# A change to a kernel

A Trainium2 kernel in raw Bass. Each change is traced through the code before it is run; then its result is given, and at the end why.

## The inputs

From the reference program:

~~~python
kernel_name = 'mk_gnn_resnorm_d4_gnn_r8_4e34e4'
~~~

The reference program's inputs, by name, type and shape:

~~~text
x: float32 [6250, 128]
src: int32 [106250]
dst: int32 [106250]
edge_type_2: int32 [106250]
edge_weight: float32 [106250]
L0_gnn_W1: float32 [128, 128]
L0_gnn_b1: float32 [128]
L0_gnn_W2: float32 [128, 128]
L0_gnn_b2: float32 [128]
L0_gnn_eps: float32 []
L0_gnn_gamma: float32 [128]
L0_gnn_beta: float32 [128]
L1_gnn_Wl0: float32 [128, 256]
L1_gnn_bl0: float32 [256]
L1_gnn_Wr0: float32 [128, 256]
L1_gnn_Wl1: float32 [256, 128]
L1_gnn_bl1: float32 [128]
L1_gnn_Wr1: float32 [256, 128]
L1_gnn_scale0: float32 []
L1_gnn_scale1: float32 []
L2_gnn_Wm: float32 [257, 128]
L2_gnn_bm: float32 [128]
L2_gnn_W1: float32 [256, 128]
L2_gnn_b1: float32 [128]
L2_gnn_W2: float32 [128, 128]
L2_gnn_b2: float32 [128]
L3_gnn_W_data: float32 [128, 128]
L3_gnn_b_data: float32 [128]
L3_gnn_W_control: float32 [128, 128]
L3_gnn_b_control: float32 [128]
L3_gnn_W_self: float32 [128, 128]
L3_gnn_b_self: float32 [128]
~~~

## The kernel

This version passes the check below. Parts that the changes do not touch are left out, as marked.

~~~python
from contextlib import ExitStack
import numpy as np
import concourse.bass as bass
from concourse import mybir
F32 = mybir.dt.float32
BF16 = mybir.dt.bfloat16
I32 = mybir.dt.int32
AX_X = mybir.AxisListType.X
ALU = mybir.AluOpType
ACT = mybir.ActivationFunctionType
P = 128
H = 128
H2 = 256
N = 6250
E = 106250
NT = -(-N // P)
NP = NT * P
N_ET = -(-E // P)
STEPS = N_ET + NT - 1
SC = -(-STEPS // P)
ROWS = SC * P
LAG = NT - 1
RING = 64
SLOT = 264
UP = 136
AHEAD = RING - LAG
GROUPS = (4,) * 11 + (3, 1, 1)
START = [sum(GROUPS[:g]) for g in range(len(GROUPS) + 1)]
NG = len(GROUPS)
GMAX = max(GROUPS)
OH_BATCH = 4
OH_RING = 3 * OH_BATCH
REGS = 8
# ... lines 34 to 39 left out
CH = 4
NCH = -(-N_ET // CH)
TURN, BACK = 2, 3
# ... lines 43 to 73 left out
REC_STEP, REC = 4, 64
WIN_EDGES = REC - REC_STEP + 1
PAIRS = NP // 4
SETS = 2 * -(-PAIRS // P)
# ... lines 78 to 93 left out
WSETS = SPANS + SETS
HALF_SETS = WSETS // 2
WINDOW_CHUNKS = ((0, HALF_SETS - SPANS), (HALF_SETS - SPANS, SETS))
# ... lines 97 to 102 stand in the diff
BATCH = 6
LEAD, REST = 4, 2
FIRST_STEPS = {"l3": SPAN + BATCH}
class Count:
    def __init__(self, sem):
        self.sem, self.n = sem, 0
    def up(self):
        self.n += 1
        return 1
# ... lines 112 to 131 left out
def region(buf, g, width, half=0):
    words = GMAX * H2 // (2 if g >= NG - 2 else 1)
    at0 = (words if g == NG - 1 else 0) + half * words // 2
# ... lines 135 to 164 left out
    order = [step for _, step in steps[:FIRST_STEPS.get(layer, 0)]]
# ... lines 166 to 171 left out
def dense_schedule(layer):
    stages, order = REGULAR[layer], product_order(layer)
    done = {j: n for n, (kind, j, q) in enumerate(order) if q == (SPAN if kind == "rows" else POS) - 1}
    late = [START[NG - 2], START[NG - 1]]
# ... lines 176 to 204 left out
def chunk_tiles(c):
    return range(c * CH, min((c + 1) * CH, N_ET))
class Plan:
    def __init__(self, k, layer, regular):
        self.k, self.layer, self.regular = k, layer, regular
# ... lines 210 to 217 left out
        self.before = LAYERS[:LAYERS.index(layer)]
# ... lines 219 to 224 left out
    def sem(self, stage):
        return self.k.sem(f"stage_{stage}")
# ... lines 227 to 237 left out
        if self.regular and layer in DENSE:
# ... lines 239 to 242 left out
    def landed(self, i):
        n = self.slots(self.layer)[0]
        slot = i % n
        earlier = sum(len(range(slot, self.slots(x)[1], self.slots(x)[0])) for x in self.before if slot < self.slots(x)[0])
        return self.k.gathered[slot], 16 * (earlier + i // n + 1)
# ... lines 248 to 265 left out
    T = k.nc.tensor
# ... lines 267 to 276 left out
def wait_landed(k, p, s):
    if s == 0 or p.newest(s) != p.newest(s - 1):
        k.nc.tensor.wait_ge(*p.landed(p.newest(s)))
def vector_one_hots(k, p, s, locs):
    V, n = k.nc.vector, min(OH_BATCH, STEPS - s)
# ... lines 282 to 285 left out
def vector_add(k, p, s, cols, n_banks):
    V = k.nc.vector
# ... lines 288 to 293 left out
    dst = k.ACC[:, bass.ds(V.snap(k.ve_regs[s % REGS], min_val=0, max_val=(NT - 1) * SLOT), cols)]
    V.tensor_tensor(dst, dst, place(s, k.bank[:n_banks], cols), ALU.add).then_inc(p.added, 1)
# ... lines 296 to 302 left out
def gpsimd_gathers(k, p, table, width, start):
    G = k.nc.gpsimd
    for i in range(start, N_ET):
        if i >= RING:
            G.wait_ge(p.product, p.last_step_of(i - RING) + 1)
        if i >= AHEAD:
            G.wait_ge(*p.landed(i - AHEAD))
        gather(k, p, i, table, width)
def gather(k, p, i, table, width, at=0):
    k.nc.gpsimd.indirect_dma_start(
        k.RG3[:, i % RING, at:at + width], None, table,
        bass.IndirectOffsetOnAxis(ap=k.SRC[:, i:i + 1], axis=0)).then_inc(p.landed(i)[0], 16)
def turn(k, g, src, width, banks, sem):
# ... lines 316 to 322 left out
def copy_out(k, g, dst, width, banks, sem):
    for b, lo in enumerate(range(0, GROUPS[g] * width, 512)):
# ... lines 325 to 327 left out
def copy_aux(k, g, banks, sem, dst=None):
    dst = k.AUX3[:, gslice(g), :] if dst is None else dst
# ... lines 330 to 344 left out
def vector_stats(k, p, g, src, stage):
    V, at0 = k.nc.vector, GMAX // 2 if g == NG - 1 else 0
    for q, j in enumerate(gtiles(g)):
        V.bn_stats(k.ST[:, at0 + q, :], src(j)).then_inc(k.order.sem, k.order.up())
# ... lines 349 to 356 left out
    V = k.nc.vector
# ... lines 358 to 365 left out
def scalar_squares(k, p, g, which, src, width, stage):
    A, n = k.nc.scalar, k.junk
    if k.squared:
        A.wait_ge(*k.squared)
    at0 = n.n
    for q, j in enumerate(gtiles(g)):
        if q >= 4:
            A.wait_ge(n.sem, at0 + q - 3)
# ... lines 374 to 386 left out
    V, o = k.nc.vector, k.order
# ... lines 388 to 393 left out
    V, o = k.nc.vector, k.order
# ... lines 395 to 404 left out
def store(k, p, what, g, dst, src, e=None):
# ... lines 406 to 408 left out
    e.dma_start(dst, src).then_inc(p.stored(what, g)[0], 16)
def tensor_l0(k, p):
    T = k.nc.tensor
    def node(stage, g):
# ... lines 413 to 417 left out
        elif stage == "first":
            T.wait_ge(*p.at("copy", g))
# ... lines 420 to 434 left out
    V, o = k.nc.vector, k.order
# ... lines 436 to 489 left out
    A = k.nc.scalar
# ... lines 491 to 529 left out
def tensor_l1a(k, p):
    T = k.nc.tensor
    def node(stage, g):
# ... lines 533 to 535 left out
        elif stage == "first":
            T.wait_ge(*p.at("copy", g))
# ... lines 538 to 557 left out
    V = k.nc.vector
# ... lines 559 to 609 left out
    A = k.nc.scalar
# ... lines 611 to 653 left out
    S = k.nc.sync
# ... lines 655 to 661 left out
def tensor_l1b(k, p):
    T = k.nc.tensor
    def node(stage, g):
# ... lines 665 to 667 left out
        elif stage == "first":
            T.wait_ge(*p.at("copy", g))
# ... lines 670 to 684 left out
    V = k.nc.vector
# ... lines 686 to 738 left out
    A = k.nc.scalar
# ... lines 740 to 774 left out
    S = k.nc.sync
# ... lines 776 to 785 left out
    rows = wide(region(k.HT, g, H2), H2)
    return ((rows[:, :, 0:H], k.ACCB3[:, gslice(g), 0:3 * H]),
            (rows[:, :, H:H2], wide(region(k.ZT, g, 3 * H // 2).bitcast(BF16), 3 * H)))
def store_messages(k, p, g, e):
    e.wait_ge(*p.at("lo", g))
    for n, (_, pieces) in enumerate(message_pieces(k, g)):
        store(k, p, ("l3", "l3b")[n], g, k.pieces["l3"].rearrange("(t p k) c -> k p t c", p=P, k=2)[n][:, gslice(g), :], pieces, e)
def tensor_l2(k, p):
    T = k.nc.tensor
    def node(stage, g):
# ... lines 796 to 798 left out
        elif stage == "first":
            T.wait_ge(*p.at("copy", g))
# ... lines 801 to 815 left out
    def newest_ready(s):
        if s == 0 or p.newest(s) // CH != p.newest(s - 1) // CH:
            T.wait_ge(k.sem("l2_back_copied"), p.newest(s) // CH + 1)
    def steps(which):
        for s in which:
            tensor_step(k, p, s, H + 1, 2, newest_ready)
# ... lines 822 to 832 stand in the diff
    for c in range(NCH):
        steps(k.slots[c][0])
        steps(k.slots[c][1])
# ... lines 836 to 841 left out
        for q in range(len(chunk_tiles(c))):
            t = T.transpose(k.bank[BACK][:, q * P:(q + 1) * P], k.SCAN[c % 2][:, q * P:(q + 1) * P], k.IDENT)
# ... lines 844 to 848 left out
def vector_l2(k, p):
    V, o = k.nc.vector, k.order
    def node(stage, g):
# ... lines 852 to 881 left out
        elif stage == "rest":
            V.wait_ge(*p.at("hi", g))
            for b, (rows, pieces) in enumerate(message_pieces(k, g)):
                t = V.tensor_tensor(rows, rows, pieces[:, :, 0:H], ALU.subtract)
            t.then_inc(p.sem(stage), 1)
        elif stage == "lo":
            V.wait_ge(*p.at("mid", g))
            for b, (rows, pieces) in enumerate(message_pieces(k, g)):
                t = V.tensor_tensor(pieces[:, :, 2 * H:3 * H], rows, pieces[:, :, H:2 * H], ALU.subtract)
            t.then_inc(p.sem(stage), 1)
    def steps(which):
        for s in which:
            vector_step(k, p, s, k.LOCEND, H + 1, 2)
# ... lines 895 to 901 stand in the diff
                                   ALU.add).then_inc(k.sem("l2_message"), 1)
    V.memset(k.ACC3[:, :, H:H + 1], 0.0).then_inc(k.sem("l2_acc_set"), 1)
    V.memset(k.RG3[:, :, H:H + 1], 1.0).then_inc(k.sem("l2_ones_set"), 1)
    for i in range(2 * CH):
        message(i)
    V.wait_ge(k.sem("l2_acc_set"), 1)
# ... lines 908 to 914 stand in the diff
            V.wait_ge(k.sem("l2_scanned"), c)
        V.tensor_tensor_scan(k.SCAN[c % 2][:, 0:n], k.MASK[:, c % 2, 0:n], k.bank[TURN][:, 0:n],
                             k.SCAN[(c - 1) % 2][:, 511:512] if c else -BIG, ALU.min,
                             ALU.max).then_inc(k.sem("l2_scanned"), 1)
        message((c + 2) * CH)
        steps(k.slots[c][0])
        message((c + 2) * CH + 1)
        steps(k.slots[c][1])
        message((c + 2) * CH + 2)
        steps(k.slots[c][2])
        message((c + 2) * CH + 3)
# ... lines 926 to 931 left out
def scalar_l2(k, p):
    A = k.nc.scalar
    def node(stage, g):
# ... lines 935 to 939 left out
        elif stage == "relu":
# ... lines 941 to 943 left out
            if before_group(g) >= 0 and p.regular:
                A.wait_ge(*p.at("lo", before_group(g)))
# ... lines 946 to 955 left out
        elif stage in ("hi", "mid"):
            A.wait_ge(*p.at("table" if stage == "hi" else "rest", g))
# ... lines 958 to 966 left out
    for c in range(NCH):
# ... lines 968 to 970 left out
        n, slot = len(chunk_tiles(c)), c * CH % RING
        A.wait_ge(k.sem("l2_back"), c + 1)
        if c * CH + CH > AHEAD:
            A.wait_ge(p.product, c * CH + CH - AHEAD)
        A.copy(k.RG3[:, slot:slot + n, 0:H], wide(k.bank[BACK][:, 0:n * P], P)).then_inc(k.sem("l2_back_copied"), 1)
        steps(k.slots[c][3])
    steps(k.slots[NCH][0])
    for stage, g in p.tail:
        node(stage, g)
        if stage == "lo":
            store_messages(k, p, g, A)
# ... lines 982 to 990 stand in the diff
    S = k.nc.sync
    def steps(which):
# ... lines 993 to 995 left out
    def node(stage, g):
        if stage == "table" and not p.regular:
            S.wait_ge(*p.at("table", g))
            store(k, p, "l3", g, table_rows(k.tab["l3"], g, 2), wide(region(k.HT, g, H2), H2))
        elif stage == "lo" and (stage, g) not in p.tail:
            store_messages(k, p, g, S)
    def load_mask(c):
        if c >= 2:
# ... lines 1004 to 1009 stand in the diff
        S.dma_start(k.SRCG[:], k.span3_dram).then_inc(k.sem("load_nodes"), 16)
    for c in range(NCH):
        if c + 2 < NCH:
            load_mask(c + 2)
        for which in k.slots[c]:
            steps(which)
    steps(k.slots[NCH][0])
    if not p.regular:
        for i in range(N_ET - AHEAD, N_ET):
            S.wait_ge(*p.landed(i))
# ... lines 1020 to 1035 left out
    T = k.nc.tensor
# ... lines 1037 to 1043 left out
    V = k.nc.vector
# ... lines 1045 to 1074 left out
    A = k.nc.scalar
# ... lines 1076 to 1090 left out
    S = k.nc.sync
# ... lines 1092 to 1107 left out
PIECE_CHUNKS = [(t, min(t + 4, NT)) for t in range(0, NT, 4)]
EARLY_PIECES = 7
def tensor_spans(k):
    T = k.nc.tensor
# ... lines 1112 to 1117 left out
    T, (first, last) = k.nc.tensor, TURNS[n]
# ... lines 1119 to 1127 left out
    V, o, n = k.nc.vector, k.order, len(MANY) * SPAN
# ... lines 1129 to 1143 left out
def vector_keys(k, n):
    V, o, (a, b) = k.nc.vector, k.order, WINDOW_CHUNKS[n]
    m = (b - a) * REC
    dst, src = k.RECW[n][:, :, 0:REC], k.RECW[n][:, :, REC:2 * REC]
# ... lines 1148 to 1154 left out
    V.tensor_scalar(low7, src, P - 1, None, ALU.bitwise_and).then_inc(k.sem("win_split"), 1)
# ... lines 1156 to 1158 left out
def scalar_cast(k, n):
    A, (a, b) = k.nc.scalar, WINDOW_CHUNKS[n]
    A.wait_ge(k.sem("win_split"), n + 1)
    A.copy(k.WTYP[:, a:b, :], wide(k.WTYPE[:, 0:(b - a) * REC], REC))
    A.copy(k.WSRC[:, a:b, :], wide(k.WLOW[:, 0:(b - a) * REC], REC)).then_inc(k.sem("win_cast"), 1)
def scalar_turned_table(k, n, which, bank):
    A, (first, last) = k.nc.scalar, TURNS[n]
    m, table = min(last * P, PAIRS) - first * P, (k.KT, k.ST16, k.KT1)[which]
    A.wait_ge(k.sem("win_turned"), 3 * n + which + 1)
    A.copy(table[:, first * P:first * P + m, :], bank[:, 0:m].unsqueeze(2).to_broadcast([P, m, 2])).then_inc(k.sem("win_copied"), 1)
def vector_piece(k, i):
    V, (a, b) = k.nc.vector, PIECE_CHUNKS[i]
    V.wait_ge(k.sem("x_hi"), i + 1)
    if i >= 3:
        V.wait_ge(k.sem("x_lo"), i - 2)
    V.tensor_tensor(k.R1[i % 3][:, 0:b - a, :], k.X[:, a:b, :], k.XP0[:, a:b, 0, :], ALU.subtract).then_inc(k.sem("x_rest"), 1)
def vector_last_piece(k, i):
    V, (a, b) = k.nc.vector, PIECE_CHUNKS[i]
    V.wait_ge(k.sem("x_mid"), i + 1)
    V.tensor_tensor(k.XP0[:, a:b, 2, :], k.R1[i % 3][:, 0:b - a, :], k.XP0[:, a:b, 1, :], ALU.subtract).then_inc(k.sem("x_lo"), 1)
# ... lines 1179 to 1184 left out
def scalar_middle_piece(k, i):
    A, (a, b) = k.nc.scalar, PIECE_CHUNKS[i]
    A.wait_ge(k.sem("x_rest"), i + 1)
    A.copy(k.XP0[:, a:b, 1, :], k.R1[i % 3][:, 0:b - a, :]).then_inc(k.sem("x_mid"), 1)
# ... lines 1189 to 1210 left out
    T, i = k.nc.tensor, p.from_matrix.index(j)
# ... lines 1212 to 1223 left out
        for n, (counts, rows) in enumerate(terms):
# ... lines 1225 to 1231 left out
def tensor_rows(k, p, j, t, own):
    T, i = k.nc.tensor, p.from_rows.index(j)
    s, width, bank = SPAN * i + t, H2 if p.layer == "l1b" else H, rows_bank(k, p, j)
# ... lines 1235 to 1248 left out
    T.wait_ge(*p.landed(s))
# ... lines 1250 to 1252 left out
    V, (i, t) = k.nc.vector, divmod(b * BATCH, SPAN)
# ... lines 1254 to 1266 left out
def gpsimd_rows(k, p, between=None):
    G, n = k.nc.gpsimd, SLOTS[p.layer]
    for i, j in enumerate(p.from_rows):
        for t in range(SPAN):
# ... lines 1271 to 1273 left out
            if s >= n:
                G.wait_ge(*p.stepped(s - n + 1))
            G.indirect_dma_start(k.rows[p.layer][s % n], None, k.pieces[p.layer],
                                 bass.IndirectOffsetOnAxis(ap=k.SRCG[:, at:at + 1], axis=0)).then_inc(p.landed(s)[0], 16)
# ... lines 1278 to 1289 left out
def store_pieces(k, p, g, table, pieces, what, e=None):
    (e or k.nc.sync).wait_ge(*p.at("lo", g))
    store(k, p, what, g, table_rows(table, g), pieces[:, gslice(g), :, :].rearrange("p t k c -> p t (k c)"), e)
def row_pieces_hi(k, p, g, dst, src, stage):
    k.nc.scalar.copy(dst, src).then_inc(p.sem(stage), 1)
def row_pieces_rest(k, p, g, dst, src, piece, stage):
    k.nc.vector.tensor_tensor(dst, src, piece, ALU.subtract).then_inc(p.sem(stage), 1)
def tensor_counts(k, i, u):
    T, unit, half = k.nc.tensor, UNITS * i + u, 2 * i + u // 4
# ... lines 1299 to 1308 left out
def dense_tensor_l0(k, p):
    T = k.nc.tensor
    def node(stage, g):
# ... lines 1312 to 1318 left out
        elif stage == "first":
            T.wait_ge(*p.at("copy", g))
# ... lines 1321 to 1340 left out
    for which in range(3):
# ... lines 1342 to 1345 left out
    T.wait_ge(k.sem("x_lo"), len(PIECE_CHUNKS))
# ... lines 1347 to 1366 left out
def dense_vector_l0(k, p):
    V, o = k.nc.vector, k.order
# ... lines 1369 to 1392 left out
    def places_out(late):
        V.wait_ge(k.sem("l0_places_turned"), 1 + late)
# ... lines 1395 to 1401 left out
    def sum_up(j):
        g, row = group_of(j), gbuf_row(k, 0, H)(j)
        V.wait_ge(*tile_done(p, j))
        if first_of_group(p, j) and g >= 2:
            V.wait_ge(*p.at("lo", buffer_before(g)))
            V.wait_ge(*p.at("mid", buffer_before(g)))
# ... lines 1408 to 1410 left out
    def node(stage, g):
# ... lines 1412 to 1451 left out
        elif stage == "rest":
            V.wait_ge(*p.at("hi", g))
            row_pieces_rest(k, p, g, aux, gbuf(k, g, 0, H), k.XB[:, gslice(g), 0, :], stage)
        elif stage == "lo":
            V.wait_ge(*p.at("mid", g))
# ... lines 1457 to 1493 left out
def dense_scalar_l0(k, p):
    A = k.nc.scalar
# ... lines 1496 to 1505 left out
    def node(stage, g):
# ... lines 1507 to 1509 left out
        elif stage == "relu":
            A.wait_ge(*p.at("first", g))
            if before_group(g) < 0:
                A.wait_ge(k.sem("park"), 16 * 3)
# ... lines 1514 to 1532 left out
        elif stage == "hi":
            A.wait_ge(*p.at("table", g))
            A.wait_ge(k.sem("store_x_pieces"), 16 * (len(PIECE_CHUNKS) + 2))
# ... lines 1536 to 1541 left out
    for i, (a, b) in enumerate(PIECE_CHUNKS):
        A.copy(k.XP0[:, a:b, 0, :], k.X[:, a:b, :]).then_inc(k.sem("x_hi"), 1)
# ... lines 1544 to 1549 left out
    for which in range(3):
# ... lines 1551 to 1553 left out
    A.wait_ge(k.sem("park"), 16 * 2)
# ... lines 1555 to 1569 left out
def dense_gpsimd_l0(k, p):
    G = k.nc.gpsimd
    def step_rows():
        G.wait_ge(*k.prepared("mask"))
# ... lines 1574 to 1578 left out
    G.wait_ge(k.sem("span_copied"), 1)
    G.wait_ge(k.sem("store_x_pieces"), 16 * len(PIECE_CHUNKS))
    gpsimd_rows(k, p, step_rows)
def dense_sync_l0(k, p):
    S = k.nc.sync
    S.wait_ge(*k.prepared("bases"))
    for n in range(2):
        S.dma_start(k.bases_dram[n].rearrange("(c p) -> c p", p=P), k.BROW2[:, n * P:(n + 1) * P]).then_inc(k.sem("park"), 16)
    S.wait_ge(k.sem("span_copied"), 2)
    S.dma_start(k.span3_dram, k.SPANT).then_inc(k.sem("load_spans"), 16)
    for i, (a, b) in enumerate(PIECE_CHUNKS):
        S.wait_ge(k.sem("x_lo"), i + 1)
        S.dma_start(k.pieces["l0"].rearrange("(t p) c -> p t c", p=P)[:, a:b, :],
                    k.XP0[:, a:b, :, :].rearrange("p t k c -> p t (k c)")).then_inc(k.sem("store_x_pieces"), 16)
    def prepared(n):
        if n == max(TURN_AT) + 2:
            S.wait_ge(k.sem("win_copied"), 3 * len(TURNS))
            S.dma_start(k.keys_dram[0], k.KT1.rearrange("p c d -> p (c d)")).then_inc(k.sem("store_x_pieces"), 16)
            S.dma_start(k.keys_dram[1], k.ST16.rearrange("p c d -> p (c d)")).then_inc(k.sem("store_x_pieces"), 16)
        if n == PLACES_AT + 8:
            S.wait_ge(k.sem("l0_places_copied"), 2)
            S.dma_start(k.loc_dram, k.LATER_NXT).then_inc(k.sem("park"), 16)
# ... lines 1601 to 1620 left out
def dense_tensor_l1a(k, p):
    T = k.nc.tensor
    def node(stage, g):
# ... lines 1624 to 1632 left out
        elif stage == "first":
            T.wait_ge(*p.at("copy", g))
# ... lines 1635 to 1644 left out
    for n, (kind, j, q) in enumerate(p.order):
# ... lines 1646 to 1648 left out
            tensor_sums(k, p, j, q, lambda i, s: [(slab(k, "l1a", i), k.XB[:, s, :, :].rearrange("p k c -> p (k c)"))])
        for stage, g in p.due.get(n, ()):
            node(stage, g)
# ... lines 1652 to 1658 stand in the diff
        if first_of_group(p, j) and g >= 2:
            V.wait_ge(*p.at("lo", buffer_before(g)))
        V.tensor_reduce(gbuf_row(k, 0, H)(j), sums_of(k, p, j), AX_X, ALU.add).then_inc(p.summed, 1)
    def node(stage, g):
# ... lines 1663 to 1696 left out
        elif stage == "rest":
            V.wait_ge(*p.at("hi", g))
# ... lines 1699 to 1706 left out
                                    wide(k.bank[low(g)[b]][:, 0:n * H], H), spread(k.bl1, n, H), ALU.add)
            t.then_inc(p.sem(stage), 1)
# ... lines 1709 to 1717 stand in the diff
        for stage, g in p.due.get(n, ()):
            node(stage, g)
    for stage, g in p.tail:
        node(stage, g)
def dense_scalar_l1a(k, p):
    A = k.nc.scalar
    def node(stage, g):
# ... lines 1725 to 1755 left out
        elif stage == "hi":
# ... lines 1757 to 1759 left out
            A.wait_ge(*p.at("hturn", g))
            copy_out(k, g, k.ZT, H2, banks_of(g), p.sem(stage))
# ... lines 1762 to 1768 stand in the diff
        node(stage, g)
        if stage == "lo":
# ... lines 1771 to 1774 left out
def dense_sync_l1a(k, p):
    S, ahead = k.nc.sync, len(k.slabs["l1a"])
    def node(stage, g):
# ... lines 1778 to 1780 left out
        elif stage == "lo":
            store_pieces(k, p, g, k.pieces["l1b"], k.XP1, "pieces1")
    def reload(i, h):
        if i + ahead < len(COUNTED):
# ... lines 1785 to 1791 stand in the diff
        if kind == "matrix" and q == 0 and j != COUNTED[0]:
            reload(COUNTED.index(j) - 1, 1)
# ... lines 1794 to 1800 left out
    for stage, g in p.tail:
        if stage != "lo":
            node(stage, g)
def tensor_typed_counts(k, i, u):
    T, unit, quarter = k.nc.tensor, UNITS * i + u, 4 * i + u // 2
# ... lines 1806 to 1816 left out
def dense_tensor_l1b(k, p):
    T = k.nc.tensor
    def node(stage, g):
# ... lines 1820 to 1824 left out
        elif stage == "first":
            T.wait_ge(*p.at("copy", g))
# ... lines 1827 to 1849 left out
    V = k.nc.vector
# ... lines 1851 to 1855 left out
        bank = rows_bank(k, p, j) if j in p.from_rows else k.bank[p.from_matrix.index(j) % N_SUMS]
# ... lines 1857 to 1910 left out
        for n, (dst, values, numbers) in enumerate(((k.TKEY, KEYS, k.IOTAB1), (k.TSRC, P, k.IOTAB))):
# ... lines 1912 to 1937 left out
    A = k.nc.scalar
# ... lines 1939 to 1983 left out
def dense_sync_l1b(k, p):
    S, ahead = k.nc.sync, len(k.slabs["l1b"])
# ... lines 1986 to 1990 left out
    def load_nodes(g):
        S.wait_ge(*p.stored("nodes", g))
        S.dma_start(k.ACC3[:, gslice(g), 0:H], k.nodes_dram[:, gslice(g), 0:H]).then_inc(k.sem("load_nodes"), 16)
        S.dma_start(k.AUX3[:, gslice(g), :], k.nodes_dram[:, gslice(g), H:H2]).then_inc(k.sem("load_nodes"), 16)
# ... lines 1995 to 2030 left out
    early = [g for stage, g in sum(p.due.values(), []) if stage == "table"]
    S.wait_ge(p.product, 2 * len(p.from_matrix))
# ... lines 2033 to 2039 stand in the diff
    for g in early:
# ... lines 2041 to 2047 stand in the diff
            load_nodes(g)
def load_messages(k, p, g):
    S = k.nc.sync
    S.wait_ge(*p.stored("l3", g))
    S.wait_ge(*p.stored("l3b", g))
    S.dma_start(k.YP[:, gslice(g), :], k.pieces["l3"].rearrange("(t p k) c -> p t (k c)", p=P, k=2)[:, gslice(g), :]).then_inc(
        k.sem("park"), 16)
def load_typed_slab(k, p, i, h):
    if i < len(TYPED):
        a, b = ((0, HALF), (HALF, NT))[h]
        for buf, dram in ((k.slabs["l3"], k.counts_dram[TYPED[i]]), (k.slabs1, k.typed_dram[i])):
            k.nc.sync.dma_start(buf[i % 2][:, a:b, :].rearrange("p s d -> p (s d)"),
                                dram[:, a * P:b * P]).then_inc(slab_landed(k, p, i, h)[0], 16)
# ... lines 2061 to 2064 left out
def dense_tensor_l3(k, p):
    T = k.nc.tensor
    def node(stage, g):
# ... lines 2068 to 2071 left out
        elif stage == "first":
            T.wait_ge(*p.at("copy", g))
            products(k, g, lambda q: blocks(k.ZT, g, q), [k.wst[:]], H, high(g), p.sem(stage))
    for n, (kind, j, q) in enumerate(p.order):
        if kind == "rows":
# ... lines 2077 to 2083 stand in the diff
            node(stage, g)
    for stage, g in p.tail:
        node(stage, g)
def dense_vector_l3(k, p):
    V, o = k.nc.vector, k.order
    def first_type(i, h):
# ... lines 2090 to 2094 left out
        t = V.tensor_tensor(both, both, k.slabs1[i % 2][:, a:b, :], ALU.subtract)
# ... lines 2096 to 2139 left out
def dense_scalar_l3(k, p):
    A = k.nc.scalar
    def node(stage, g):
        if stage == "copy":
# ... lines 2144 to 2151 left out
    for n in range(len(p.order)):
        for stage, g in p.due.get(n, ()):
            node(stage, g)
# ... lines 2155 to 2161 stand in the diff
    def output(g):
        S.wait_ge(*p.at("normalise", g))
        full = min(START[g + 1], N // P)
# ... lines 2165 to 2192 left out
def prep_gpsimd(k, a):
    G = k.nc.gpsimd
    G.wait_ge(k.load_dst.sem, k.load_dst.n)
    G.tensor_copy(k.IDB, k.IDENT)
    G.tensor_copy(k.IOTAB, k.IOTA)
    G.tensor_scalar(k.IOTAB1, k.IOTA, float(P), None, ALU.add).then_inc(k.sem("prep_numbers"), 1)
    G.wait_ge(*k.prepared("tile_index"))
    G.indirect_dma_start(k.BROWS, None, a["dst_rows"],
                         bass.IndirectOffsetOnAxis(ap=k.TKI, axis=0)).then_inc(k.sem("gather_boundary_rows"), 16)
    G.wait_ge(k.sem("win_starts"), 1)
# ... lines 2203 to 2205 left out
    for n, (first, last) in enumerate(WINDOW_CHUNKS):
        G.wait_ge(k.sem("win_starts"), n + 1)
# ... lines 2208 to 2211 left out
def prep_tensor(k, a):
    T = k.nc.tensor
# ... lines 2214 to 2239 left out
    T.transpose(k.bank[7][0:SC, 3 * P:4 * P], k.SLF[:, SC:2 * SC], k.IDENT).then_inc(k.prepared("slots_turned")[0], 1)
def prep_vector(k, a):
    V, o, col, TK, BK = k.nc.vector, k.prep_order, k.col, k.TK, k.BK
# ... lines 2243 to 2252 left out
        rows = k.PS[:, 0:HALF_SETS // 3, 0:3 * (P + 1)].rearrange("p b (s e) -> p b s e", e=P + 1)
# ... lines 2254 to 2285 left out
    V.tensor_tensor(k.APART, k.ZT[:, 0:ROWS].bitcast(I32), k.HT[:, 0:ROWS].bitcast(I32), ALU.subtract).then_inc(o.sem, o.up())
# ... lines 2287 to 2299 left out
    V.tensor_scalar(col(2600, P), k.BROWF, k.BOUND, None, ALU.is_lt, ALU.add, accum_out=k.CNT).then_inc(o.sem, o.up())
# ... lines 2301 to 2330 left out
    V.tensor_tensor(DIFF, ROWF[:, 0:NT], ROWF[:, P:P + NT], ALU.subtract).then_inc(o.sem, o.up())
# ... lines 2332 to 2335 left out
    V.tensor_tensor(DIFF, DIFF, NSTEP, ALU.subtract).then_inc(o.sem, o.up())
# ... lines 2337 to 2343 left out
        V.tensor_tensor_reduce(out=col(4800 + 64 * c, NT), in0=GE, in1=DIFF, scale=1.0, scalar=0.0, op0=ALU.mult,
                               op1=ALU.add, accum_out=ISUM[:, c:c + 1]).then_inc(o.sem, o.up())
# ... lines 2346 to 2364 left out
    V.tensor_scalar(k.APART, k.APART, 2.0, None, ALU.is_lt, ALU.add, accum_out=k.BAD[:, 2:3])
# ... lines 2366 to 2374 left out
    V.tensor_scalar(SLI, k.ISI, RING - 1, None, ALU.bitwise_and).then_inc(o.sem, o.up())
# ... lines 2376 to 2385 left out
def prep_sync(k, a):
    S = k.nc.sync
    def load(count, dst, src):
        S.dma_start(dst, src).then_inc(count.sem, 16)
# ... lines 2390 to 2396 left out
    rows = lambda v: v.rearrange("p (c e) -> p c e", e=P)
# ... lines 2398 to 2424 left out
def places_gpsimd(k):
    G = k.nc.gpsimd
    G.wait_ge(*k.prepared("bases"))
    for c in range(SC):
        for rows, src in ((k.DCUR, k.dst_table), (k.DNXT, k.next_rows)):
# ... lines 2430 to 2433 left out
    T = k.nc.tensor
# ... lines 2435 to 2441 left out
def places_vector(k):
    V, o = k.nc.vector, k.order
# ... lines 2444 to 2457 left out
    for n, dst in enumerate((k.LOC, k.LOCEND)):
        for h in range(2):
            c0, c1 = (0, 4) if h == 0 else (4, SC)
            V.wait_ge(k.sem("prep_places_turned"), 2 * n + h + 1)
            V.tensor_copy(dst[:, c0 * P:c1 * P], k.bank[2 * n + h][:, 0:(c1 - c0) * P]).then_inc(k.sem("prep_tables"), 1)
def places_sync(k):
    S = k.nc.sync
    S.wait_ge(*k.prepared("bases"))
    for dst, src in ((k.SRC, k.src_cols), (k.TYPE, k.type_cols), (k.WEIGHT, k.weight_cols), *k.late_weights):
        S.dma_start(dst, src).then_inc(k.load_src.sem, 16)
# ... lines 2468 to 2473 left out
SRC_A, SRC_B, SLAB = NT * 384, 4 * NT * 64, NT * 64
PARK = SRC_A + SRC_B + 2 * 4 * H2
# ... lines 2476 to 2485 left out
def build(nc, a, out):
    ctx = ExitStack()
    with ctx:
# ... lines 2489 to 2491 left out
        def sem(name):
            if name not in named:
                named[name] = scope[-1].enter_context(nc.semaphore(name))
            return named[name]
# ... lines 2496 to 2501 left out
        def dram(name, shape, dt=F32):
            return nc.dram_tensor(name, shape, dt, kind="Internal").ap()
        k.sem = sem
        k.prepared = prepared
        k.X = sb("x_nodes", [P, NT, H])
        k.ARENA = sb("arena", [P, ARENA])
        k.RING = sb("ring_of_rows", [P, RING_WORDS])
        k.SRC, k.WEIGHT = k.RING[:, 0:N_ET].bitcast(I32), k.RING[:, N_ET:2 * N_ET]
        k.SCAN = [k.RING[:, 2 * N_ET + n * 512:2 * N_ET + (n + 1) * 512] for n in range(2)]
        k.SRCG, k.DLG = sb("span_sources", [P, len(MANY) * SPAN], I32), sb("span_targets", [P, len(MANY) * SPAN, 2], BF16)
        k.CST = sb("consts", [P, 3 * P + 3 * SC + 1 + NT + 2 * WSETS])
# ... lines 2513 to 2532 left out
        park = at(PARK, 2 * ROWS + ROWS + 512)
# ... lines 2534 to 2536 left out
        sa = at(0, SRC_A)
# ... lines 2538 to 2549 left out
        k.rows = {"l0": rows_at(k.RING, 192), "l1a": rows_at(k.RING, 192), "l1b": rows_at(sb_[:, 2 * SLAB:2 * SLAB + 14 * 384], 384),
                  "l3": rows_at(k.RING, 192)}
# ... lines 2552 to 2583 left out
        scratch = sb_[:, 4 * SETS * 32:]
# ... lines 2585 to 2591 left out
        k.IDENT, k.SHIFT2, k.IOTA = k.CST[:, 0:P], k.CST[:, 0:2 * P], k.CST[:, 2 * P:3 * P]
# ... lines 2593 to 2598 left out
        k.ACC3, k.RG3 = wide(k.ACC[:, :], SLOT), wide(k.RG[:, :], SLOT)
# ... lines 2600 to 2602 left out
        k.bank = [k.PS[:, b, :] for b in range(8)]
# ... lines 2604 to 2615 left out
        k.wms, k.bm = sb("l2_wm", [P, 2, H]), sb("l2_bm", [P, H])
# ... lines 2617 to 2620 left out
        k.ww, k.wst = gap[1][:, 5 * H:6 * H], gap[1][:, 6 * H:7 * H]
        k.late_weights = (
            (k.ww, a["l2_wm"][2 * H:2 * H + 1, :].to_broadcast([P, H])),
            (k.w1_2, a["l2_w1"].rearrange("(k p) h -> p k h", p=P)), (k.w2_2, a["l2_w2"]),
# ... lines 2625 to 2630 stand in the diff
        k.mask_dram = dram("scan_mask", [1, ROWS * P], BF16)
        k.src3_dram = dram("src_type_cols", [P, N_ET], I32)
        k.aux1 = dram("h1_wr1", [NP, H])
        k.counts_dram = dram("edge_counts", [NT, P, NT * P], BF16)
        k.pieces = {"l0": dram("x_pieces", [NP, 3 * H], BF16), "l1a": dram("l1_pieces", [NP, 3 * H], BF16),
                    "l1b": dram("h1_pieces", [NP, 3 * H2], BF16), "l3": dram("message_pieces", [2 * NP, 3 * H], BF16)}
        k.keys_dram = dram("typed_keys", [2, P, 2 * PAIRS], BF16)
        k.span3_dram = dram("span_messages", [P, len(MANY) * SPAN], I32)
        k.typed_dram = dram("typed_counts", [len(TYPED), P, NT * P], BF16)
        k.nodes_dram = dram("l2_nodes", [P, NT, H2])
        k.loc_dram, k.bases_dram = dram("places", [P, ROWS]), dram("step_bases", [2, ROWS], I32)
        k.dst_table, k.records = a["dst_rows"], a["records"]
        k.gathered = [sem(f"gathered{n}") for n in range(AHEAD)]
# ... lines 2644 to 2651 left out
        k.DPREV, k.AHEAD, k.APART = marks[:, 0:ROWS].bitcast(I32), marks[:, ROWS:2 * ROWS].bitcast(I32), marks[:, 2 * ROWS:3 * ROWS]
# ... lines 2653 to 2670 left out
        def program(regular):
            k.order, k.junk, k.squared = Count(k.prep_order.sem), Count(sem("scalar_squared")), None
            k.order.n = k.prep_order.n
            k.slots = l2_slots(regular)
            plan = None
            if not regular:
# ... lines 2677 to 2680 left out
            for layer in LAYERS:
                before, plan = plan, Plan(k, layer, regular)
                programs = (DENSE_PROGRAMS if plan.dense else LAYER_PROGRAMS)[layer]
                for e, write in zip((nc.tensor, nc.vector, nc.scalar, nc.gpsimd, nc.sync), programs):
# ... lines 2685 to 2691 stand in the diff
                        after_layer(k, e, before)
# ... lines 2693 to 2700 stand in the diff
        def branch(regular):
            common = set(named)
            with ExitStack() as own:
                scope.append(own)
                program(regular)
# ... lines 2706 to 2712 left out
def kernel(**k):
    import concourse.bacc as bacc
    from concourse.bass_utils import run_bass_kernel_spmd as run
    def padded(v, n, fill):
        v = np.asarray(v)
        return np.concatenate([v, np.full((n - v.shape[0],) + v.shape[1:], fill, v.dtype)])
    src, dst = np.asarray(k["src"]), np.asarray(k["dst"])
    tiles = lambda v: padded(v, N_ET * P, 0).reshape(N_ET, P).T
    edge_rows = lambda v: padded(v, ROWS * P, NO_NODE).reshape(ROWS, P)
    consts = np.zeros((P, 3 * P + 3 * SC + 1 + NT + 2 * WSETS), np.float32)
# ... lines 2723 to 2738 left out
    rows_of = lambda v, fill: np.lib.stride_tricks.sliding_window_view(padded(v, E + ahead + REC, fill), REC)[:E + ahead:REC_STEP]
    source_and_type = np.stack([src, np.asarray(k["edge_type_2"])], axis=1).astype(np.int16).view(np.int32)[:, 0]
    records = np.concatenate([rows_of(dst, NO_NODE), rows_of(source_and_type, 0)], axis=1).astype(np.int32)
    next_half = REC // REC_STEP
    r = lambda name: np.asarray(k[name]).reshape(1, -1)
    arrays = {
        "x": padded(k["x"], NP, 0), "src_cols": tiles(src), "type_cols": tiles(k["edge_type_2"]),
        "dst_rows": edge_rows(dst), "next_rows": edge_rows(dst[1:]),
        "prev_rows": edge_rows(np.concatenate([np.full(1, NO_NODE, dst.dtype), dst])),
        "row_before": edge_rows(np.concatenate([np.zeros(P, dst.dtype), dst])),
# ... lines 2749 to 2755 stand in the diff
        "l1_wl0": k["L1_gnn_Wl0"], "l1_wr0": k["L1_gnn_Wr0"], "l1_wl1": k["L1_gnn_Wl1"], "l1_wr1": k["L1_gnn_Wr1"],
        "l1_bl0": r("L1_gnn_bl0"), "l1_bl1": r("L1_gnn_bl1"),
        "l2_wm": k["L2_gnn_Wm"], "l2_bm": r("L2_gnn_bm"), "l2_w1": k["L2_gnn_W1"], "l2_b1": r("L2_gnn_b1"),
# ... lines 2759 to 2768 left out
~~~

## The check

Each version is built for the chip and then run in the instruction-level simulator with its race detector on. The run must end, and the outputs must be finite and agree with the reference within bounds. A version can fail by a data race, a semaphore race, a deadlock, NaN or inf, wrong values, a read of memory that it has not written, or a refusal by the build. The simulator fills memory that was never written with NaN and refuses most reads of bytes that still belong to an earlier tile.

## Change 1, to the kernel above

~~~diff
--- before.py
+++ after.py
@@ -97,6 +97,8 @@
 TURNS = [(a, min(a + 4, SETS // 2)) for a in range(0, SETS // 2, 4)]
 TURN_AT = {4 + 2 * n: (1 + n // 3, n % 3) for n in range(3 * (len(TURNS) - 1))}
 PLACES_AT = 30
+WEIGHTS_AT = 12
+PARKED = 3 + 2 + 1 + 2
 PREPARED = ("compared", "tile_index", "bounds", "step_tile", "bad", "flag", "slots", "mask", "bases")
 PREPARED_BY_TENSOR = ("counted", "spread", "bad_summed", "slots_turned")
 SLOTS = {"l0": 14, "l1a": 14, "l1b": 14, "l3": 14}
@@ -822,11 +824,21 @@
             if s in p.due:
                 node(*p.due[s])
     def turn_messages(c):
-        T.wait_ge(k.sem("l2_message"), chunk_tiles(c)[-1] + 1)
+        tiles = chunk_tiles(c)
+        if not p.regular:
+            T.wait_ge(k.sem("l2_message"), tiles[-1] + 1)
         if c:
             T.wait_ge(k.sem("l2_scanned"), c)
-        for q, i in enumerate(chunk_tiles(c)):
-            t = T.transpose(k.bank[TURN][:, q * P:(q + 1) * P], k.RG3[:, i % RING, UP:UP + H], k.IDENT)
+        if p.regular:
+            T.wait_ge(k.sem(f"load_mask_{c % 2}"), 32 * (c // 2 + 1))
+            T.matmul(k.bank[TURN][:, 0:len(tiles) * P], k.WW9, k.W9[c % 2][:, 0:len(tiles) * P], start=True, stop=False)
+        for q, i in enumerate(tiles):
+            rows, turned = k.RG3[:, i % RING, UP:UP + H], k.bank[TURN][:, q * P:(q + 1) * P]
+            if p.regular:
+                T.wait_ge(*p.landed(i))
+                t = T.matmul(turned, rows, k.IDENT, start=False, stop=i == tiles[-1])
+            else:
+                t = T.transpose(turned, rows, k.IDENT)
         t.then_inc(k.sem("l2_turned"), 1)
     turn_messages(0)
     T.wait_ge(k.sem("l2_acc_set"), 1)
@@ -895,7 +907,7 @@
             if s in p.due:
                 node(*p.due[s])
     def message(i):
-        if i < N_ET:
+        if i < N_ET and not p.regular:
             V.wait_ge(*p.landed(i))
             rows = k.RG3[:, i % RING, UP:UP + H]
             V.scalar_tensor_tensor(rows, k.ww[:], k.WEIGHT[:, i:i + 1], rows, ALU.mult,
@@ -908,7 +920,7 @@
     for c in range(NCH):
         n = len(chunk_tiles(c)) * P
         V.wait_ge(k.sem("l2_turned"), c + 1)
-        V.wait_ge(k.sem(f"load_mask_{c % 2}"), 16 * (c // 2 + 1))
+        V.wait_ge(k.sem(f"load_mask_{c % 2}"), (32 if p.regular else 16) * (c // 2 + 1))
         if c >= 2:
             V.wait_ge(k.sem("l2_back"), c - 1)
         if c:
@@ -982,9 +994,11 @@
 def gpsimd_l2(k, p):
     G = k.nc.gpsimd
     for i in range(N_ET):
-        if i >= AHEAD:
+        if i >= AHEAD and p.regular and i % CH == 0:
+            G.wait_ge(k.sem("l2_turned"), (i - AHEAD) // CH + 1)
+        if i >= AHEAD and not p.regular:
             G.wait_ge(k.sem("l2_message"), i - AHEAD + 1)
-        if i >= RING and i % CH == 0:
+        if i >= RING and i % CH == 0 and not p.regular:
             G.wait_ge(k.sem("l2_turned"), (i - RING) // CH + 1)
         gather(k, p, i, k.tab["l2"], H, UP)
 def sync_l2(k, p):
@@ -1004,6 +1018,9 @@
             S.wait_ge(k.sem("l2_scanned"), c - 1)
         S.dma_start(k.MASK[:, c % 2, :], k.mask_dram[0:1, c * 512:(c + 1) * 512].to_broadcast([P, 512])).then_inc(
             k.sem(f"load_mask_{c % 2}"), 16)
+        if p.regular:
+            m = len(chunk_tiles(c)) * P
+            S.dma_start(k.W9[c % 2][:, 0:m], k.weight_parts_dram[:, c * CH * P:c * CH * P + m]).then_inc(k.sem(f"load_mask_{c % 2}"), 16)
     load_mask(0)
     load_mask(1)
     if p.regular:
@@ -1652,7 +1669,7 @@
     for stage, g in p.tail:
         node(stage, g)
 def dense_vector_l1a(k, p):
-    V = k.nc.vector
+    V, o = k.nc.vector, k.order
     def sum_up(j):
         g = group_of(j)
         V.wait_ge(*tile_done(p, j))
@@ -1709,9 +1726,23 @@
         elif stage == "lo":
             V.wait_ge(*p.at("mid", g))
             row_pieces_rest(k, p, g, k.XP1[:, gslice(g), 1, :], gbuf(k, g, 0, H2), k.XP1[:, gslice(g), 0, :], stage)
+    def weight_parts(late):
+        V.wait_ge(k.sem("x_mid" if late else "x_hi"), len(PIECE_CHUNKS) + 1)
+        for whole, (hi, mid, lo) in ((k.EW, k.EW_PARTS), (k.EWW, k.EWW_PARTS)):
+            if late:
+                if whole is k.EWW:
+                    V.wait_ge(o.sem, o.n)
+                t = V.tensor_tensor(lo, whole, mid, ALU.subtract)
+                if whole is k.EW:
+                    t.then_inc(o.sem, o.up())
+            else:
+                t = V.tensor_tensor(whole, whole, hi, ALU.subtract)
+        t.then_inc(k.sem("x_lo" if late else "x_rest"), 1)
     vector_rows_hot(k, p, 0)
     vector_rows_hot(k, p, 1)
     for n in range(len(p.order)):
+        if n in (WEIGHTS_AT + 4, WEIGHTS_AT + 12):
+            weight_parts(n > WEIGHTS_AT + 4)
         for done in p.sum_at.get(n, ()):
             sum_up(done)
         vector_after_step(k, p, n)
@@ -1762,7 +1793,17 @@
         elif stage == "mid":
             A.wait_ge(*p.at("rest", g))
             row_pieces_hi(k, p, g, k.XP1[:, gslice(g), 0, :], gbuf(k, g, 0, H2), stage)
+    def weight_parts(late):
+        if late:
+            A.wait_ge(k.sem("x_rest"), len(PIECE_CHUNKS) + 1)
+        else:
+            A.wait_ge(k.sem("park"), 16 * (3 + 2))
+        for whole, (hi, mid, lo) in ((k.EW, k.EW_PARTS), (k.EWW, k.EWW_PARTS)):
+            t = A.copy(mid if late else hi, whole)
+        t.then_inc(k.sem("x_mid" if late else "x_hi"), 1)
     for n in range(len(p.order)):
+        if n in (WEIGHTS_AT, WEIGHTS_AT + 8):
+            weight_parts(n > WEIGHTS_AT)
         for stage, g in p.due.get(n, ()):
             node(stage, g)
     for stage, g in p.tail:
@@ -1785,7 +1826,18 @@
             S.wait_ge(p.product, 2 * i + h + 1)
             S.wait_ge(*slab_stored(k, i + ahead))
             load_slab(k, p, i + ahead, h)
+    def store_weights():
+        S.wait_ge(k.sem("x_lo"), len(PIECE_CHUNKS) + 1)
+        for n in range(3):
+            for m in range(3):
+                S.dma_start(k.weight_parts_dram[3 * n + m:3 * n + m + 1, :].rearrange("o (p e) -> (o p) e", p=P),
+                            k.EW_PARTS[n]).then_inc(k.sem("store_x_pieces"), 16)
+            S.dma_start(k.row_parts_dram[n:n + 1, :], k.EWW_PARTS[n]).then_inc(k.sem("store_x_pieces"), 16)
+    S.dma_start(k.EW, k.weights).then_inc(k.sem("park"), 16)
+    S.dma_start(k.EWW, k.weights_row).then_inc(k.sem("park"), 16)
     for n in range(len(p.order) + STORE_LAG):
+        if n == WEIGHTS_AT + 16:
+            store_weights()
         kind, j, q = p.order[n] if n < len(p.order) else ("", 0, 0)
         if kind == "matrix" and q == HALF // POS:
             reload(COUNTED.index(j), 0)
@@ -2033,7 +2085,6 @@
     S.wait_ge(*p.stepped(SPAN * len(p.from_rows)))
     S.wait_ge(k.sem("l1b_counted"), UNITS * len(TYPED))
     S.dma_start(k.SRC, k.src_cols).then_inc(k.sem("park"), 16)
-    S.dma_start(k.WEIGHT, k.weight_cols).then_inc(k.sem("park"), 16)
     S.wait_ge(k.sem("store_typed"), 16 * len(TYPED))
     for dst, src in ((k.LOCEND, k.loc_dram), (k.BASES, k.bases_dram)):
         S.dma_start(dst, src).then_inc(k.sem("park"), 16)
@@ -2041,7 +2092,8 @@
         load_nodes(g)
     for g in (NG - 4, NG - 3):
         S.wait_ge(*p.stored("nodes", g))
-    for dst, src in k.late_weights:
+    S.wait_ge(k.sem("store_x_pieces"), 16 * (len(PIECE_CHUNKS) + 2 + 12))
+    for dst, src in k.regular_weights:
         S.dma_start(dst, src).then_inc(k.sem("load_nodes"), 16)
     for g in range(NG):
         if g not in early:
@@ -2077,7 +2129,7 @@
             tensor_rows(k, p, j, q, None)
         else:
             if j == TYPED[0] and q == 0:
-                T.wait_ge(k.sem("park"), 16 * (3 + 2 + 2 + NG))
+                T.wait_ge(k.sem("park"), 16 * (PARKED + NG))
             tensor_sums(k, p, j, q, lambda i, s: [(k.slabs["l3"][i % 2], k.YP[:, s, 0:3 * H]),
                                                   (k.slabs1[i % 2], k.YP[:, s, 3 * H:6 * H])])
         for stage, g in p.due.get(n, ()):
@@ -2155,7 +2207,7 @@
     for stage, g in p.tail:
         node(stage, g)
 def dense_gpsimd_l3(k, p):
-    k.nc.gpsimd.wait_ge(k.sem("load_nodes"), 32 * NG + 16 * len(k.late_weights) + 16)
+    k.nc.gpsimd.wait_ge(k.sem("load_nodes"), 32 * NG + 16 * len(k.regular_weights) + 16)
     gpsimd_rows(k, p)
 def dense_sync_l3(k, p):
     S = k.nc.sync
@@ -2625,6 +2677,17 @@
             (k.b2_2, a["l2_b2"].to_broadcast([P, H])), (k.wst, a["l3_wst"]), (k.wdc[:, 0, :], a["l3_wdt"]),
             (k.wdc[:, 1, :], a["l3_wct"]), (k.bdc[:, 0:H], a["l3_bd"].to_broadcast([P, H])),
             (k.bdc[:, H:H2], a["l3_bc"].to_broadcast([P, H])), (k.bs, a["l3_bs"].to_broadcast([P, H])))
+        split = lambda v, at0, n: [v[:, at0 + m * ((n + 1) // 2):at0 + (m + 1) * ((n + 1) // 2)].bitcast(BF16)[:, 0:n] for m in range(3)]
+        scratch = sa[:, NT * 192 + 2 * SLAB:]
+        k.weights, k.weights_row = a["weights"], a["l2_wm"][2 * H:2 * H + 1, :]
+        k.EW, k.EW_PARTS = scratch[:, 0:N_ET], split(scratch, N_ET, N_ET)
+        rows = scratch[0:1, N_ET + 3 * ((N_ET + 1) // 2):]
+        k.EWW = rows[:, 0:H]
+        k.EWW_PARTS = [*split(rows, H, H)[0:2], scratch[0:1, 0:H // 2].bitcast(BF16)]
+        k.weight_parts_dram, k.row_parts_dram = dram("weight_parts", [9, N_ET * P], BF16), dram("weight_row_parts", [3, H], BF16)
+        k.WW9 = k.ww[0:9, 0:H // 2].bitcast(BF16)
+        k.W9 = [k.RING[0:9, N_ET + n * 256:N_ET + (n + 1) * 256].bitcast(BF16) for n in range(2)]
+        k.regular_weights = (*((k.WW9[3 * n:3 * n + 3, :], k.row_parts_dram) for n in range(3)), *k.late_weights[1:])
         k.src_cols, k.type_cols, k.weight_cols, k.next_rows = a["src_cols"], a["type_cols"], a["weight_cols"], a["next_rows"]
         k.tab = {"l0": a["x"], "l1a": dram("tab_l1a", [NP, H]), "l1b": dram("tab_l1b", [NP, H2]),
                  "l2": dram("tab_l2", [NP, H]), "l3": dram("tab_l3", [2 * NP, H])}
@@ -2685,7 +2748,7 @@
                     if layer == "l2" and regular and e is nc.gpsimd:
                         for g in (NG - 2, NG - 1):
                             e.wait_ge(*before.stored("l2", g))
-                        e.wait_ge(sem("park"), 16 * (3 + 2 + 2))
+                        e.wait_ge(sem("park"), 16 * PARKED)
                         write(k, plan)
                         continue
                     if before:
@@ -2693,8 +2756,8 @@
                     elif not regular:
                         after_preparation(k, e)
                     if layer == "l2" and regular:
-                        e.wait_ge(sem("load_nodes"), 32 * NG + 16 * len(k.late_weights))
-                        e.wait_ge(sem("park"), 16 * (3 + 2 + 2))
+                        e.wait_ge(sem("load_nodes"), 32 * NG + 16 * len(k.regular_weights))
+                        e.wait_ge(sem("park"), 16 * PARKED)
                     if layer == "l3" and not regular:
                         e.wait_ge(sem("load_src3"), 16)
                     write(k, plan)
@@ -2749,7 +2812,8 @@
         "ahead_rows": padded(dst[WIN_EDGES:], ROWS * P, 2 * NO_NODE).reshape(ROWS, P),
         "records": np.concatenate([records[:-next_half], records[next_half:]], axis=1),
         "thresholds": window.T.reshape(1, -1).astype(np.int16),
-        "weight_cols": tiles(k["edge_weight"]), "consts": consts,
+        "weight_cols": tiles(k["edge_weight"]),
+        "weights": padded(k["edge_weight"], N_ET * P, 0).reshape(P, N_ET), "consts": consts,
         "l0_w1t": k["L0_gnn_W1"].T, "l0_w2t": k["L0_gnn_W2"].T, "l0_b1": r("L0_gnn_b1"), "l0_b2": r("L0_gnn_b2"),
         "l0_gamma": r("L0_gnn_gamma"), "l0_beta": r("L0_gnn_beta"), "l0_eps": r("L0_gnn_eps"),
         "l1_scale0": r("L1_gnn_scale0"), "l1_scale1": r("L1_gnn_scale1"),
~~~

### Trace

Step 1. Hunks in order.
- Constants: WEIGHTS_AT = 12, PARKED = 8.
- tensor_l2.turn_messages: the regular branch adds a K=9 matmul into bank TURN, then identity matmuls on RG3.
- vector_l2.message: off when regular; its mask wait becomes 32 per round.
- gpsimd_l2: the throttle moves from l2_message to l2_turned.
- sync_l2.load_mask: a second DMA, into W9[c % 2], on the same semaphore.
- dense l1a vector, scalar and sync: EW and EWW are loaded, split into three bf16 parts and stored, on park, x_hi, x_rest, x_mid, x_lo, store_x_pieces.
- dense_sync_l1b: the WEIGHT load goes, a store_x_pieces wait comes, late_weights becomes regular_weights.
- l3 and l2 entry: new totals for park and load_nodes.
- build: new views and two DRAM tensors. Host: a new "weights" array.

Step 2. Numbers. N_ET = 831, NT = 49, NCH = 208 with three tiles in chunk 207, AHEAD = 16, RING = 64, SLAB = 3136 words, SRC_A = 18816 words, PIECE_CHUNKS has 13 entries.

Step 3. Do the new views fit? scratch starts at 9408 + 6272 = 15680 and has 3136 words. EW takes 0:831 and the three parts take 416 words each, to 2079. rows starts there: EWW 0:128, parts at 128:192 and 192:256. The discarded third slice ends at 2079 + 320 = 2399, still inside. The last EWW part is scratch[0:1, 0:64], on top of EW in partition 0; that needs ordering, taken in step 5. W9 occupies RING words 831 to 1343, below SCAN at 1662 and above SRC. Each holds 512 bf16 values in 256 words.

Step 4. Is the arithmetic the old message? DRAM row 3n+m holds edge-weight part n, and `k.WW9[3 * n:3 * n + 3, :]` takes all three row parts, so row 3n+m of WW9 is part m. The nine products sum to weight times ww. Host order is `reshape(P, N_ET)`, written back as "o (p e)", so the row is linear by edge. Chunk c reads from c*512; tile q, lane p is edge (4c+q)*128+p, which is how tiles() lays SRC. The gathered rows times IDENT give rows.T, features by edges, as the transpose did. The last chunk has m = 384 in both the DMA and the matmul.

Step 5. l1a split, by hand. A waits park at 80: three DMAs from l0 and two here. A writes hi and raises x_hi to 14; V waits 14, subtracts in place and raises x_rest to 14; A waits, writes mid and raises x_mid to 14; V waits and writes lo. Each pair raises its `x_` semaphore on its second instruction only, but the Trainium skill gives ACT and DVE strict FIFO queues. Could the EWW lo write destroy EW before it is read? V's EW lo increments o.sem, then `V.wait_ge(o.sem, o.n)` precedes the EWW write, and A's read of EW finished before x_mid. That closes. V reading its own in-place result is ordered through x_rest and x_mid.

Step 6. Could S at n = 28 hang on x_lo >= 14? V supplies it at n = 24, needing A at n = 20, V at 16, A at 12. Each waits only on strictly earlier schedule places, and S has issued everything for n below 28 by then. No cycle shows in the printed lines.

Step 7. park: l0 gives 3, l1a 2, l1b SRC plus LOCEND and BASES 3, so 8 = PARKED; l3's wait adds NG. store_x_pieces: 13 + 2 in l0, then 9 + 3, and the wait asks 13 + 2 + 12. regular_weights is three DMAs plus late_weights without its first; entry waits use its length. SRCG is issued only after S itself passed that total, so its increment cannot stand in for a missing one.

Step 8. PSUM group. The first matmul has start=True over columns 0:512 on 128 partitions. The Trainium skill's PSUM page says this clears bits over the bank and sets those it writes; the identity matmuls with start=False then add on exactly those columns. Only the last tile has stop=True. A bf16 matmul followed by fp32 ones into fp32 PSUM breaks no stated rule. Bank reuse: `T.wait_ge(k.sem("l2_scanned"), c)` before chunk c follows V's read of chunk c-1.

Step 9. W9 and masks. Two DMAs of 16 make 32 per round per parity, and both readers wait for 32*(c//2+1). Round c+2 is issued after `S.wait_ge(k.sem("l2_scanned"), c - 1)` with its own c, so after scan c, which followed l2_turned c+1. T has therefore read W9, and both earlier DMAs were fully counted. The DRAM parts are complete because S passed the store_x_pieces wait in l1b.

Step 10. Gather throttle. At i = 16 G waits l2_turned >= 1, so tiles 0 to 3 were waited on and read; gathers 16 to 19 follow. At i = 64 it waits 13, covering tiles 48 to 51, hence slot 0's tile. At i = 828 it waits 204, covering 812 to 815. Each gathered semaphore thus has one DMA in flight per round, and T's `T.wait_ge(*p.landed(i))` cannot be met early. Chunk c needs only gathers that depend on chunk c-4, so no deadlock. The removed message waits have no other printed user in the regular branch.

Step 11. Are scratch's bytes free in l1a, and are the stores finished before someone overwrites them? EW is loaded at l1a's start, and the stores' completion is awaited only late in l1b. The homes of k.slabs["l1a"], the l0 views and l1b's buffers in sa, and after_layer, are left out. The offset of two slabs past XP0's 9408 words suggests a region chosen free, but no printed line proves it. This remains open.

Step 12. Weighing. Ordering, counts, layout and arithmetic all close in the printed lines. The riskiest new access is the EWW lo write over EW, closed by `V.wait_ge(o.sem, o.n)`. The remaining risk is a data race on the scratch region, resting on unseen lines. The forecast is a pass.

Verdict before the run: it passes the check (chance of passing: 69 in 100).

### Result

The version passed the check. It also gave the right result on a Trainium2 chip.

## Why change 1 passed

A near version failed with a data race:

~~~text
RaceCondition: Single-core race (core 0)
WRITE(arena) without proper synchronization with prior op READ(arena) which is DVE instruction #944, but this WRITE is only synchronized with DVE instructions through #943.
Prior Instruction I-12991 : DVE TensorTensor wait:S[x_mid]>=14 out=[dt.bfloat16@arena_set+34686:[[73216, 128], [1, 831]]] in=[dt.float32@arena_set+15680:[[36608, 128], [1, 831]], dt.bfloat16@arena_set+33854:[[73216, 128], [1, 831]]] op=AluOpType.subtract 
[cut]
~~~

From that version to this one:

~~~diff
--- before.py
+++ after.py
@@ -1670,5 +1670,5 @@
         node(stage, g)
 def dense_vector_l1a(k, p):
-    V = k.nc.vector
+    V, o = k.nc.vector, k.order
     def sum_up(j):
         g = group_of(j)
@@ -1731,5 +1731,9 @@
         for whole, (hi, mid, lo) in ((k.EW, k.EW_PARTS), (k.EWW, k.EWW_PARTS)):
             if late:
+                if whole is k.EWW:
+                    V.wait_ge(o.sem, o.n)
                 t = V.tensor_tensor(lo, whole, mid, ALU.subtract)
+                if whole is k.EW:
+                    t.then_inc(o.sem, o.up())
             else:
                 t = V.tensor_tensor(whole, whole, hi, ALU.subtract)
~~~

The tightest place is the last EWW part. `k.EWW_PARTS = [*split(rows, H, H)[0:2], scratch[0:1, 0:H // 2].bitcast(BF16)]` puts it in words 0 to 63 of `scratch` on partition 0, which are also the first words of `k.EW = scratch[:, 0:N_ET]`. In the late pass the vector engine reads EW to form its lo part, then writes EWW's lo part over those words. Two lines order them: `t.then_inc(o.sem, o.up())` on the EW subtraction and `V.wait_ge(o.sem, o.n)` before the EWW one.

The near version lacks exactly these lines. Its message names the prior read: a TensorTensor after `x_mid` >= 14, reading 831 fp32 values at arena offset 15680, which is EW at 9408 + 6272. The write it reports was synchronised only through #943, while the read is #944. The message cuts off before naming the writer, but the repair adds only a wait between that read and the EWW subtraction, and with it the check passes.

The deciding rule comes from the message and the repair: the checker wants a wait or an explicit drain between a vector instruction's read and a later overlapping write by another vector instruction, even though both are on one engine. The VectorE page says the next op does not start until the pipeline empties, but adds that one which is not held starts earlier, and its measured same-engine failure is a read after a write; no chip run of the near version is shown, so whether it would go wrong there is open. This version ran correctly there.

The trace in hindsight. Steps 3 and 5 decided it: step 3 found the overlap, and step 5 closed it with the increment and wait that the near version lacks. Step 3 also counted the words rightly: EW's parts end at 2079, and the discarded slice at 2399.

Step 10's counts, 1, 13 and 204, hold. 

Step 11 rested on left-out lines, and step 6 on the printed lines alone for its lack of a cycle. The pass settles for the simulator the doubt about the scratch region's other users.

To carry over. When a change packs a new buffer over one still being read, check for a wait or an explicit drain between the last read and the first overlapping write, even when both are on the vector engine.
